# PSUM tags and slot timing of the prologue that overlaps the conditional-mix and LoRA layers with the start of attention

A Trainium2 kernel in Tile, reviewed for correctness before it was run.

## The reference

~~~python
import numpy as np
import jax
import jax.numpy as jnp
def _softmax(x, axis=-1):
    return jax.nn.softmax(x, axis=axis)
def _gelu(x):
    return jax.nn.gelu(x, approximate=True)
def _silu(x):
    return jax.nn.silu(x)
def _sigmoid(x):
    return jax.nn.sigmoid(x)
def _layernorm(x, axis=-1, eps=1e-05):
    m = jnp.mean(x, axis=axis, keepdims=True)
    v = jnp.var(x, axis=axis, keepdims=True)
    return (x - m) / jnp.sqrt(v + eps)
def _scatter_add(tgt, idx, src, axis=0):
    return tgt.at[idx].add(src)
def _segment_sum(src, seg, n):
    return jax.ops.segment_sum(src, seg, n)
kernel_name = 'mk_cond_resid_d4_seqx_r8_33adcc'
def setup_inputs(seed: int=0):
    np.random.seed(seed)
    _w = jnp.asarray
    def _rec_inputs():
        import jax
        import jax.numpy as jnp
        _rk = jax.random.key(seed)
        x = -7.109e-05 + 0.9999 * jax.random.normal(jax.random.fold_in(_rk, 1), (64, 32, 512), jnp.float32)
        _lenS = 32 - jax.random.randint(jax.random.fold_in(_rk, 7), (64,), 0, max(1, 32 // 4) + 1, jnp.int32)
        _lenS2 = 32 - jax.random.randint(jax.random.fold_in(_rk, 8), (64,), 0, max(1, 32 // 4) + 1, jnp.int32)
        itok_B_0_15 = jax.random.randint(jax.random.fold_in(_rk, 11), (64,), 0, 16, jnp.int32)
        itok_B_6_15 = jax.random.randint(jax.random.fold_in(_rk, 12), (64,), 6, 16, jnp.int32)
        itok_Bx16_0_63 = jax.random.randint(jax.random.fold_in(_rk, 13), (64, 16), 0, 64, jnp.int32)
        itok_B_207_1644 = jax.random.randint(jax.random.fold_in(_rk, 14), (64,), 207, 1645, jnp.int32)
        return (x, itok_B_0_15, itok_B_6_15, itok_Bx16_0_63, itok_B_207_1644)
    x, itok_B_0_15, itok_B_6_15, itok_Bx16_0_63, itok_B_207_1644 = _rec_inputs()
    def _L0_cond_setup():
        import jax, jax.numpy as jnp
        import numpy as np
        B, C, T = (64, 32, 512)
        S, D = (16, 32)
        key = jax.random.key(seed)
        k1, k2, k3 = jax.random.split(key, 3)
        x = jax.random.normal(k1, (B, C, T), dtype=jnp.float32)
        condition = jax.random.randint(k2, (B,), 0, S, dtype=jnp.int64)
        bound = float(np.sqrt(6.0 / C))
        weights = jax.random.uniform(k3, (S, C, D), dtype=jnp.float32, minval=-bound, maxval=bound)
        return {'x': x, 'condition': condition, 'weights': weights}
    _L0_cond_all = _L0_cond_setup()
    _L0_cond_in = {k: v for k, v in _L0_cond_all.items() if k in ('weights',)}
    del _L0_cond_all
    def _L1_cond_setup():
        import jax, jax.numpy as jnp
        import numpy as np
        B, S, D_IN, D_OUT = (4, 256, 512, 512)
        RANK, MAX_LORAS = (16, 32)
        key = jax.random.key(seed)
        ks = jax.random.split(key, 6)
        x = jax.random.normal(ks[0], (B, S, D_IN), dtype=jnp.float32)
        adapter_ids = jax.random.randint(ks[1], (B,), 0, MAX_LORAS)
        base_weight = jax.random.normal(ks[2], (D_OUT, D_IN), dtype=jnp.float32) * D_IN ** (-0.5)
        base_bias = jax.random.normal(ks[3], (D_OUT,), dtype=jnp.float32) * 0.01
        lora_A_w = jax.random.normal(ks[4], (MAX_LORAS, RANK, D_IN), dtype=jnp.float32) * D_IN ** (-0.5)
        lora_B_w = jax.random.normal(ks[5], (MAX_LORAS, D_OUT, RANK), dtype=jnp.float32) * RANK ** (-0.5)
        return {'x': x, 'adapter_ids': adapter_ids, 'base_weight': base_weight, 'base_bias': base_bias, 'lora_A_w': lora_A_w, 'lora_B_w': lora_B_w}
    _L1_cond_all = _L1_cond_setup()
    _L1_cond_in = {k: v for k, v in _L1_cond_all.items() if k in ('base_weight', 'base_bias', 'lora_A_w', 'lora_B_w')}
    del _L1_cond_all
    def _L2_cond_setup():
        import jax, jax.numpy as jnp
        import numpy as np
        B, S, HID = (4, 128, 512)
        D, HQ, HK = (128, 32, 8)
        PAGES, PSIZE, NPP = (64, 32, 16)
        THETA = 10000.0
        EPS = 1e-06
        SCALE = 1.0 / float(np.sqrt(D))
        def _rmsnorm(t, w):
            var = jnp.mean(t * t, axis=-1, keepdims=True)
            return t * jax.lax.rsqrt(var + EPS) * w
        def _rope(t, pos):
            inv_freq = 1.0 / THETA ** (jnp.arange(0, D, 2, dtype=jnp.float32) / D)
            freqs = pos[..., None].astype(jnp.float32) * inv_freq
            cos = jnp.cos(freqs)[:, :, None, :]
            sin = jnp.sin(freqs)[:, :, None, :]
            t1, t2 = (t[..., :D // 2], t[..., D // 2:])
            return jnp.concatenate([t1 * cos - t2 * sin, t2 * cos + t1 * sin], axis=-1)
        key = jax.random.key(seed)
        ks = jax.random.split(key, 10)
        x = jax.random.normal(ks[0], (B, S, HID), jnp.float32)
        Wq = jax.random.normal(ks[1], (HQ * D, HID), jnp.float32) * 0.02
        Wk = jax.random.normal(ks[2], (HK * D, HID), jnp.float32) * 0.02
        Wv = jax.random.normal(ks[3], (HK * D, HID), jnp.float32) * 0.02
        Wo = jax.random.normal(ks[4], (HID, HQ * D), jnp.float32) * 0.02
        q_norm_w = jax.random.uniform(ks[5], (D,), jnp.float32)
        k_norm_w = jax.random.uniform(ks[6], (D,), jnp.float32)
        k_cache = jax.random.normal(ks[7], (PAGES, PSIZE, HK, D), jnp.float32)
        v_cache = jax.random.normal(ks[8], (PAGES, PSIZE, HK, D), jnp.float32)
        block_table = jnp.arange(B * NPP, dtype=jnp.int32).reshape(B, NPP)
        cache_seqlens = jax.random.randint(ks[9], (B,), 0, 475).astype(jnp.int32)
        return dict(x=x, Wq=Wq, Wk=Wk, Wv=Wv, Wo=Wo, q_norm_w=q_norm_w, k_norm_w=k_norm_w, k_cache=k_cache, v_cache=v_cache, block_table=block_table, cache_seqlens=cache_seqlens)
    _L2_cond_all = _L2_cond_setup()
    _L2_cond_in = {k: v for k, v in _L2_cond_all.items() if k in ('Wq', 'Wk', 'Wv', 'Wo', 'q_norm_w', 'k_norm_w', 'k_cache', 'v_cache')}
    del _L2_cond_all
    def _L3_cond_setup():
        import jax, jax.numpy as jnp
        import numpy as np
        NUM_CONDITIONS = 16
        IN_CH = 32
        OUT_CH = 32
        B = 64
        T = 512
        key = jax.random.key(seed)
        k_x, k_w, k_c = jax.random.split(key, 3)
        x = jax.random.normal(k_x, (B, IN_CH, T), dtype=jnp.float32)
        bound = float(np.sqrt(6.0 / IN_CH))
        weights = jax.random.uniform(k_w, (NUM_CONDITIONS, IN_CH, OUT_CH), dtype=jnp.float32, minval=-bound, maxval=bound)
        condition = jax.random.randint(k_c, (B,), 0, NUM_CONDITIONS, dtype=jnp.int64)
        return {'x': x, 'weights': weights, 'condition': condition}
    _L3_cond_all = _L3_cond_setup()
    _L3_cond_in = {k: v for k, v in _L3_cond_all.items() if k in ('weights',)}
    del _L3_cond_all
    return {'x': x, 'itok_B_0_15': itok_B_0_15, 'itok_B_6_15': itok_B_6_15, 'itok_Bx16_0_63': itok_Bx16_0_63, 'itok_B_207_1644': itok_B_207_1644, 'L0_cond_weights': _L0_cond_in['weights'], 'L1_cond_base_weight': _L1_cond_in['base_weight'], 'L1_cond_base_bias': _L1_cond_in['base_bias'], 'L1_cond_lora_A_w': _L1_cond_in['lora_A_w'], 'L1_cond_lora_B_w': _L1_cond_in['lora_B_w'], 'L2_cond_Wq': _L2_cond_in['Wq'], 'L2_cond_Wk': _L2_cond_in['Wk'], 'L2_cond_Wv': _L2_cond_in['Wv'], 'L2_cond_Wo': _L2_cond_in['Wo'], 'L2_cond_q_norm_w': _L2_cond_in['q_norm_w'], 'L2_cond_k_norm_w': _L2_cond_in['k_norm_w'], 'L2_cond_k_cache': _L2_cond_in['k_cache'], 'L2_cond_v_cache': _L2_cond_in['v_cache'], 'L3_cond_weights': _L3_cond_in['weights']}
def reference(x, itok_B_0_15, itok_B_6_15, itok_Bx16_0_63, itok_B_207_1644, L0_cond_weights, L1_cond_base_weight, L1_cond_base_bias, L1_cond_lora_A_w, L1_cond_lora_B_w, L2_cond_Wq, L2_cond_Wk, L2_cond_Wv, L2_cond_Wo, L2_cond_q_norm_w, L2_cond_k_norm_w, L2_cond_k_cache, L2_cond_v_cache, L3_cond_weights):
    import jax
    import jax.numpy as jnp
    def _L0_cond_ref(x, condition, weights):
        import jax, jax.numpy as jnp
        import numpy as np
        B, C, T = (64, 32, 512)
        S, D = (16, 32)
        W = weights[condition]
        return jnp.einsum('bct,bcd->bdt', x, W)
    def _L1_cond_ref(x, adapter_ids, base_weight, base_bias, lora_A_w, lora_B_w):
        import jax, jax.numpy as jnp
        import numpy as np
        B, S, D_IN, D_OUT = (4, 256, 512, 512)
        RANK, MAX_LORAS = (16, 32)
        result = jnp.einsum('bsd,od->bso', x, base_weight) + base_bias
        A = lora_A_w[adapter_ids]
        Bw = lora_B_w[adapter_ids]
        h = jnp.einsum('bsd,brd->bsr', x, A)
        lora_out = jnp.einsum('bsr,bor->bso', h, Bw)
        result = result + lora_out
        return result.astype(x.dtype)
    def _L2_cond_ref(x, Wq, Wk, Wv, Wo, q_norm_w, k_norm_w, k_cache, v_cache, block_table, cache_seqlens):
        import jax, jax.numpy as jnp
        import numpy as np
        B, S, HID = (4, 128, 512)
        D, HQ, HK = (128, 32, 8)
        PAGES, PSIZE, NPP = (64, 32, 16)
        THETA = 10000.0
        EPS = 1e-06
        SCALE = 1.0 / float(np.sqrt(D))
        def _rmsnorm(t, w):
            var = jnp.mean(t * t, axis=-1, keepdims=True)
            return t * jax.lax.rsqrt(var + EPS) * w
        def _rope(t, pos):
            inv_freq = 1.0 / THETA ** (jnp.arange(0, D, 2, dtype=jnp.float32) / D)
            freqs = pos[..., None].astype(jnp.float32) * inv_freq
            cos = jnp.cos(freqs)[:, :, None, :]
            sin = jnp.sin(freqs)[:, :, None, :]
            t1, t2 = (t[..., :D // 2], t[..., D // 2:])
            return jnp.concatenate([t1 * cos - t2 * sin, t2 * cos + t1 * sin], axis=-1)
        bsz, seqlen, _ = x.shape
        q = jnp.einsum('bsd,ed->bse', x, Wq).reshape(bsz, seqlen, HQ, D)
        k = jnp.einsum('bsd,ed->bse', x, Wk).reshape(bsz, seqlen, HK, D)
        v = jnp.einsum('bsd,ed->bse', x, Wv).reshape(bsz, seqlen, HK, D)
        q = _rmsnorm(q, q_norm_w)
        k = _rmsnorm(k, k_norm_w)
        pos = cache_seqlens[:, None] + jnp.arange(seqlen)[None, :]
        q = _rope(q, pos)
        k = _rope(k, pos)
        L = NPP * PSIZE
        kc = k_cache[block_table].reshape(bsz, L, HK, D)
        vc = v_cache[block_table].reshape(bsz, L, HK, D)
        k_all = jnp.concatenate([kc, k], axis=1)
        v_all = jnp.concatenate([vc, v], axis=1)
        valid_c = jnp.arange(L)[None, :] < cache_seqlens[:, None]
        valid = jnp.concatenate([valid_c, jnp.ones((bsz, seqlen), dtype=bool)], axis=1)
        rep = HQ // HK
        k_all = jnp.repeat(k_all, rep, axis=2)
        v_all = jnp.repeat(v_all, rep, axis=2)
        scores = jnp.einsum('bqhd,bkhd->bhqk', q, k_all) * SCALE
        scores = jnp.where(valid[:, None, None, :], scores, -1e+30)
        probs = jax.nn.softmax(scores, axis=-1)
        o = jnp.einsum('bhqk,bkhd->bqhd', probs, v_all)
        o = o.reshape(bsz, seqlen, HQ * D)
        return jnp.einsum('bse,de->bsd', o, Wo)
    def _L3_cond_ref(x, weights, condition):
        import jax, jax.numpy as jnp
        import numpy as np
        NUM_CONDITIONS = 16
        IN_CH = 32
        OUT_CH = 32
        B = 64
        T = 512
        W = weights[condition]
        return jnp.einsum('bct,bcd->bdt', x, W)
    x = x + _L0_cond_ref(x, itok_B_0_15, L0_cond_weights)
    x = x + _L1_cond_ref(x, itok_B_6_15, L1_cond_base_weight, L1_cond_base_bias, L1_cond_lora_A_w, L1_cond_lora_B_w)
    x = x + _L2_cond_ref(x, L2_cond_Wq, L2_cond_Wk, L2_cond_Wv, L2_cond_Wo, L2_cond_q_norm_w, L2_cond_k_norm_w, L2_cond_k_cache, L2_cond_v_cache, itok_Bx16_0_63, itok_B_207_1644)
    x = x + _L3_cond_ref(x, L3_cond_weights, itok_B_0_15)
    return x
_drawn_inputs = setup_inputs
def setup_inputs(seed=0):
    import zlib
    import numpy as np
    out = dict(_drawn_inputs(seed))
    spreads = {}
    factors = {'L1_cond_base_bias': 8.0,
     'L2_cond_Wq': 4.15,
     'L2_cond_Wk': 8.0,
     'L2_cond_Wv': 8.0,
     'L2_cond_q_norm_w': 7.211,
     'L2_cond_k_norm_w': 8.0,
     'L2_cond_k_cache': 4.24}
    for name, (base, spread) in spreads.items():
        noise = np.random.default_rng([zlib.crc32(name.encode()), seed]).standard_normal(out[name].shape)
        drawn = base * np.exp(spread * noise) if base else spread * noise
        out[name] = jnp.asarray(drawn.astype(out[name].dtype))
    for name, factor in factors.items():
        out[name] = (out[name] * factor).astype(out[name].dtype)
    return out
~~~

## The kernel before

This version deadlocked:

~~~text
DeadlockException: Deadlock detected!
Tile page_rows_764 (needed by I-765, InstDMACopy from kernel.py::185) is waiting for a slot of tag 'page_rows' (without tag= or offset=, a tile's tag is its name) of pool 'start' (bufs=4); all of that tag's slots are held by page_rows_591, page_rows_631, page_rows_668, page_rows_708.
Tile rot_785 (needed by I-786, InstTensorTensor from kernel.py::285) is waiting for a slot of tag 'rot' (without tag= or offset=, a tile's tag is its name) of pool 'start' (bufs=2); all of that tag's slots are held by rot_749, rot_754.
Tile mix_ps_827 (needed by I-828, InstMatmult from kernel.py::321) is waiting for a slot of tag 'mh' of pool 'ps_a' (bufs=1); all of that tag's slots are held by h_ps_822.
If the tiles on a line above must be live at the same time, raise bufs= for their tag or give some of them another tag.
  line 1208, in kernel: with tile.TileContext(nc) as tc:
~~~

Parts that the change does not touch are left out, as marked.

~~~python
import math
from contextlib import ExitStack
import numpy as np
import concourse.bass as bass
import concourse.tile as tile
from concourse import mybir
from concourse._compat import with_exitstack
from concourse.masks import make_identity
F32 = mybir.dt.float32
I32 = mybir.dt.int32
AF = mybir.ActivationFunctionType
ALU = mybir.AluOpType
AX = mybir.AxisListType
PSUM = bass.MemoryType.PSUM
DRAM = bass.MemoryType.DRAM
SP = mybir.EngineType.SP
ENGINES = {
    mybir.EngineType.PE,
    mybir.EngineType.DVE,
    mybir.EngineType.Activation,
    mybir.EngineType.Pool,
    SP,
}
P = 128
B, S, HID = 64, 32, 512
NT = B * S // P
NB = P // S
NC = HID // P
D = 128
HK, REP = 8, 4
NPAIR = HK // 2
NG = 2
KG = HK // NG
L = 512
LA = L + S
PAGES, PSIZE = 64, 32
NPP = L // PSIZE
RANK = 16
THETA = 10000.0
EPS = 1e-6
SCALE = 1.0 / math.sqrt(D)
ROOT = math.sqrt(D)
BIG = 1e30
CUT = 9 * PSIZE
TWO_PI = 2.0 * math.pi
TWO_PI_HI = 6.28125
TWO_PI_LO = TWO_PI - TWO_PI_HI
PI_BELOW = 3.1415925
ROUND = 12582912.0
I_COND, I_ADAPT, I_POS, I_SEQ, I_TABLE = 0, NT, 2 * NT, 3 * NT, 3 * NT + B
N_INT = I_TABLE + B * NC
# ... lines 52 to 71 left out
):
# ... lines 73 to 82 left out
    const = ctx.enter_context(tc.tile_pool(name="const", bufs=1))
    dram = ctx.enter_context(tc.tile_pool(name="dram", bufs=1, space=DRAM))
    wpool = ctx.enter_context(tc.tile_pool(name="weights", bufs=1))
    small = ctx.enter_context(tc.tile_pool(name="small", bufs=4))
    ints_sb = const.tile([P, N_INT], I32, name="ints_sb")
    nc.sync.dma_start(out=ints_sb, in_=ints)
    ident = const.tile([P, P], F32, name="ident")
    make_identity(nc, ident)
    same = const.tile([P, P], F32, name="same")
# ... lines 92 to 94 left out
    lane = const.tile([P, 1], I32, name="lane")
    nc.gpsimd.iota(lane, pattern=[[0, 1]], base=0, channel_multiplier=1)
    def lanes(name, n):
        i = const.tile([P, 1], I32, name=f"{name}_i")
        f = const.tile([P, 1], F32, name=f"{name}_f")
# ... lines 100 to 103 left out
    def rows_of(pool, name, source, n, size, lanes, times=1.0, first=0.0, tag=None):
        i = pool.tile([P, n], I32, name=name, tag=tag or name)
        for c in range(0, n, 64):
            m = min(n - c, 64)
            f = small.tile([P, 64], F32, name=f"{name}_f", tag="rows_f", bufs=2)
# ... lines 109 to 117 left out
    minus_half = const.tile([P, 1], F32, name="minus_half")
    nc.gpsimd.memset(minus_half, -0.5)
    seq_f = const.tile([P, B], F32, name="seq_f")
    key_f = const.tile([P, LA], F32, name="key_f")
    def channel_diagonal(pool, table, t):
        rows = pool.tile([P, S], F32, name="mix_rows", bufs=2)
        gather(rows, table, cond_rows[:, t : t + 1])
        diag = pool.tile([P, NB, S], F32, name="mix_diag", bufs=4)
# ... lines 126 to 133 left out
    def load_kv_weights(g, kind):
        w = wpool.tile([P, NC, KG * D], F32, name=f"w{'kv'[kind]}{g}", tag=f"w{kind}")
# ... lines 136 to 141 left out
    def load_q_weights(g, k):
        w_sb["q", k] = wpool.tile([P, NC, REP * D], F32, name=f"wq{g}_{k}", tag=f"w{2 + k}")
        nc.sync.dma_start(out=w_sb["q", k], in_=wq[KG * g + k])
    def load_o_weights(k):
        tag = f"w{(1, 0, 2, 3, 4, 5, 6, 7)[k]}"
        w_sb["o", k] = wpool.tile([P, REP, HID], F32, name=f"wo{k}", tag=tag)
        nc.sync.dma_start(out=w_sb["o", k], in_=wo[k])
    x_dram = [dram.tile([P, HID], F32, name=f"x_{t}") for t in range(NT)]
    xT_dram = [dram.tile([P, NC, P], F32, name=f"xT_{t}") for t in range(NT)]
    xS_dram = [dram.tile([P, 2, NC, P], F32, name=f"xS_{p}") for p in range(NT // 2)]
    rot_dram = [dram.tile([P, 4, D], F32, name=f"rot_{t}") for t in range(NT)]
    kT_dram = [dram.tile([PAGES, D, KG * PSIZE], F32, name=f"kT_{g}") for g in range(NG)]
    v_dram = dram.tile([PAGES * PSIZE, KG * D], F32, name="v_1")
    vn_dram = [
        [dram.tile([P, KG * D], F32, name=f"vn_{g}_{t}") for t in range(NT)] for g in range(NG)
    ]
    o_dram = [
        [dram.tile([P, KG * REP, P], F32, name=f"o_{g}_{t}") for t in range(NT)] for g in range(NG)
    ]
    with ExitStack() as l2:
        proj = ExitStack()
        proj_pool = proj.enter_context(tc.tile_pool(name="proj", bufs=1, side="right"))
        first = ExitStack()
        first_pool = first.enter_context(tc.tile_pool(name="first", bufs=1, side="right"))
        start = ExitStack()
        start_pool = start.enter_context(tc.tile_pool(name="start", bufs=1, side="right"))
        front_pool = l2.enter_context(tc.tile_pool(name="front", bufs=1))
        ps_s = l2.enter_context(tc.tile_pool(name="ps_s", bufs=1, space=PSUM))
        ps_t = l2.enter_context(tc.tile_pool(name="ps_t", bufs=1, space=PSUM))
        ps_m = l2.enter_context(tc.tile_pool(name="ps_m", bufs=1, space=PSUM))
        ps_a = first.enter_context(tc.tile_pool(name="ps_a", bufs=1, space=PSUM))
        room = {}
        LAG = 2
        VLAG = LAG + 1
        SLOTS = NB * KG
# ... lines 177 to 179 left out
        class Turn:
            def __init__(self, g, c, pool, bufs):
                self.g, self.c, self.pool, self.bufs = g, c, pool, bufs
                self.first = 2 * g * PAGES * PSIZE + c * P
                self.rows = pool.tile([P, 2, 2 * D], F32, name="page_rows", bufs=bufs[0])
# ... lines 185 to 191 left out
            def turn(self):
                if self.g:
                    self.ps = room["o"].tile([P, HID], F32, name="pageT_ps", tag="o3")
                else:
                    self.ps = ps_s.tile([P, 2 * HID], F32, name="s_ps")
# ... lines 197 to 202 left out
            def keep(self):
                self.turned = self.pool.tile(
# ... lines 205 to 208 left out
                )
            def store(self):
                c = self.c
                if self.g:
# ... lines 213 to 221 left out
        def angles():
            for name, src, scale in (("q", q_norm, -SCALE * ROOT), ("k", k_norm, ROOT)):
                raw = start_pool.tile([P, 2, D // 2], F32, name=f"{name}_raw")
                nc.sync.dma_start(out=raw.rearrange("p a b -> p (a b)"), in_=across(src, D))
                for what in ("cos", "sin"):
                    norm_w[name, what] = start_pool.tile(
# ... lines 228 to 233 left out
            freq = start_pool.tile([P, D // 2], F32, name="freq")
            nc.sync.dma_start(out=freq, in_=across(inv_freq, D // 2))
            pos = start_pool.tile([P, NT], F32, name="pos")
# ... lines 237 to 240 left out
            trig = w_sb["trig"] = wpool.tile([P, 2, NT, D // 2], F32, name="trig", tag="w8")
            first_two = wpool.tile([P, 2, NT, D // 2], F32, name="angles", tag="w6")
            last_two = wpool.tile([P, 2, n], F32, name="rests", tag="w7")
# ... lines 244 to 258 left out
                yield
            def sine(i):
                nc.vector.tensor_scalar(clipped, rest, PI_BELOW, -PI_BELOW, ALU.min, ALU.max)
                nc.scalar.activation(trig[:, i].rearrange("p t f -> p (t f)"), clipped, AF.Sin)
            yield
            nc.vector.tensor_scalar(turns, flat, 1.0 / TWO_PI, ROUND, ALU.mult, ALU.add)
            yield
            nc.vector.tensor_scalar(turns, turns, ROUND, None, ALU.subtract)
            yield
            nc.vector.scalar_tensor_tensor(rest, turns, -TWO_PI_HI, flat, ALU.mult, ALU.add)
            yield
            nc.vector.scalar_tensor_tensor(rest, turns, -TWO_PI_LO, rest, ALU.mult, ALU.add)
            yield
            yield from wrap(math.pi, ALU.is_gt, -TWO_PI)
            yield from wrap(-math.pi, ALU.is_lt, TWO_PI)
            sine(1)
            yield
            nc.vector.tensor_scalar(rest, rest, 0.25 * TWO_PI, None, ALU.add)
            yield
            yield from wrap(math.pi, ALU.is_gt, -TWO_PI)
            sine(0)
        def rotary(t):
            rot = start_pool.tile([P, 4, D], F32, name="rot", bufs=2)
            for i, (name, what) in enumerate(
                (("q", "cos"), ("q", "sin"), ("k", "cos"), ("k", "sin"))
            ):
                nc.vector.tensor_tensor(
                    rot[:, i, :].rearrange("p (a b) -> p a b", a=2),
                    w_sb["trig"][:, ("cos", "sin").index(what), t, :]
                    .unsqueeze(1)
                    .to_broadcast([P, 2, D // 2]),
                    norm_w[name, what],
                    ALU.mult,
                )
            rot_of[t] = rot
        def store_rotary(t):
            nc.sync.dma_start(out=rot_dram[t], in_=rot_of.pop(t))
        class First:
            def __init__(self, t):
                self.t = t
                self.x = first_pool.tile([P, HID], F32, name="x_sb", bufs=5)
                nc.sync.dma_start(out=self.x, in_=x[t * P : (t + 1) * P, :])
            def fetch(self):
                self.rows = first_pool.tile([P, S], F32, name="mix_rows", bufs=2)
                gather(self.rows, w0, cond_rows[:, self.t : self.t + 1])
                if self.t % 2 == 0:
                    at = slice(self.t // 2, self.t // 2 + 1)
                    lora["a"] = first_pool.tile([P, HID], F32, name="a_rows")
                    gather(lora["a"], lora_a, lora["rows"][:, at])
                    lora["b"] = first_pool.tile([P, HID], F32, name="b_rows", bufs=2)
                    gather(lora["b"], lora_b, lora["rows"][:, at])
                self.b_rows = lora["b"]
            def diagonal(self):
                self.diag = first_pool.tile([P, NB, S], F32, name="mix_diag", bufs=2)
                nc.vector.tensor_tensor(
                    self.diag,
                    self.rows.unsqueeze(1).to_broadcast([P, NB, S]),
                    same.rearrange("p (j c) -> p j c", j=NB),
                    ALU.mult,
                )
            def mix(self):
                self.ps = ps_a.tile([P, HID], F32, name="mix_ps", tag="mh")
                nc.tensor.matmul(
                    self.ps,
                    lhsT=self.diag.rearrange("p j c -> p (j c)"),
                    rhs=self.x,
                    start=True,
                    stop=True,
                )
            def add(self):
                nc.vector.tensor_tensor(self.x, self.ps, self.x, ALU.add)
            def bias(self):
                nc.gpsimd.tensor_tensor(self.x, self.x, lora["bias"], ALU.add)
            def turn(self, src, name, tag):
                self.ps_of_turn = ps_a.tile([P, NC, P], F32, name=f"{name}_ps", tag=tag)
                for c in range(NC):
                    nc.tensor.transpose(
                        self.ps_of_turn[:, c, :], src[:, c * P : (c + 1) * P], ident
                    )
            def turn_a(self):
                self.turn(lora["a"], "aT", "to")
            def keep_a(self):
                lora["aT"] = first_pool.tile([P, NC, P], F32, name="aT")
                nc.scalar.copy(lora["aT"], self.ps_of_turn)
            def turn_x(self):
                self.turn(self.x, "x1T", "tx")
            def keep_x(self):
                self.xT = first_pool.tile([P, NC, P], F32, name="x1T", bufs=2)
                nc.scalar.copy(self.xT, self.ps_of_turn)
            def ranks(self):
                self.h = ps_a.tile([P, P], F32, name="h_ps", tag="mh")
                for c in range(NC):
                    nc.tensor.matmul(
                        self.h,
                        lhsT=lora["aT"][:, c, :],
                        rhs=self.xT[:, c, :],
                        start=(c == 0),
                        stop=(c == NC - 1),
                    )
            def own_ranks(self):
                self.hT = first_pool.tile([P, P], F32, name="hT", bufs=2)
                nc.vector.tensor_tensor(self.hT, self.h, lora["mask"][self.t % 2], ALU.mult)
            def linear(self, chunks):
                if chunks[0] == 0:
                    self.ps = ps_a.tile([P, HID], F32, name="l1_ps", tag="l")
                for c in chunks:
                    nc.tensor.matmul(
                        self.ps,
                        lhsT=self.xT[:, c, :] if c < NC else self.hT,
                        rhs=lora["base"][:, c, :] if c < NC else self.b_rows,
                        start=(c == 0),
                        stop=(c == NC),
                    )
            def turn_out(self):
                self.turn(self.x, "x2T", "to")
            def keep_out(self):
                p, i = divmod(self.t, 2)
                pool = first_pool if p else proj_pool
                name = "ab"[i]
                self.x2T = pool.tile([P, NC, P], F32, name=f"x_{name}")
                nc.scalar.copy(self.x2T, self.ps_of_turn)
                if p == 0:
                    pair_of[0].x[name] = self.x2T
            def sums(self):
                p = self.t // 2
                pool = first_pool if p else proj_pool
                a, b = first_of[self.t - 1].x2T, self.x2T
                s = pool.tile([P, NC, P], F32, name="x_12")
                nc.vector.tensor_tensor(s[:, lo], b[:, lo], b[:, hi], ALU.add)
                nc.vector.tensor_tensor(s[:, hi], s[:, lo], a[:, lo], ALU.subtract)
                r = pool.tile([P, NC, P], F32, name="x_34")
                nc.vector.tensor_tensor(r[:, lo], a[:, lo], b[:, lo], ALU.subtract)
                nc.vector.tensor_tensor(r[:, hi], a[:, hi], s[:, hi], ALU.subtract)
                self.s = s, r
                if p == 0:
                    pair_of[0].x["12"], pair_of[0].x["34"] = s, r
            def store_x(self):
                nc.sync.dma_start(out=x_dram[self.t], in_=self.x)
            def store(self):
                nc.sync.dma_start(out=xT_dram[self.t], in_=self.x2T)
            def store_sums(self):
                for i in (0, 1):
                    nc.sync.dma_start(out=xS_dram[self.t // 2][:, i], in_=self.s[i])
        lora = {}
        last_scores = []
        class Step:
            def __init__(self, s):
                self.g, self.t = steps[s]
                self.qT = {}
        class Pair:
            def __init__(self, i):
                self.g, p = divmod(i, NT // 2)
# ... lines 411 to 418 left out
            def load(self, name):
# ... lines 420 to 425 left out
                self.x[name] = proj_pool.tile([P, NC, P], F32, name=f"x_{name}")
                nc.sync.dma_start(out=self.x[name], in_=src)
            def load_rotary(self):
                for i, step in enumerate(self.steps):
                    step.rot = proj_pool.tile([P, 4, D], F32, name=f"rot_{i}")
                    nc.sync.dma_start(out=step.rot, in_=rot_dram[step.t])
        class Plain:
# ... lines 433 to 435 left out
            def project(self, c):
                if c == 0:
                    self.ps = ps_m.tile([P, HID], F32, name="proj_ps", tag="m")
# ... lines 439 to 445 left out
            def take_values(self):
                self.v = proj_pool.tile([P, KG * D], F32, name="v_rows")
# ... lines 448 to 450 left out
            def take_keys(self, norm):
                norm.raw = proj_pool.tile([P, REP, D], F32, name="raw", bufs=6)
                nc.scalar.copy(norm.raw, self.ps.rearrange("p (h d) -> p h d", h=REP))
        def block_sum(b, what):
# ... lines 455 to 457 left out
            if what != 3 and w_sb["sum", what] is None:
                w_sb["sum", what] = wpool.tile(
# ... lines 460 to 476 left out
        class Block:
            ORDER = (
# ... lines 479 to 488 left out
            def project(self, i, c):
                x, half, w = self.ORDER[i]
                if c == 0:
                    self.ps = ps_m.tile([P, HID], F32, name="proj_ps", tag="m")
# ... lines 493 to 499 left out
            def new(self):
                return proj_pool.tile([P, REP, D], F32, name="raw", bufs=6)
# ... lines 502 to 505 left out
            def take(self, i, norm):
# ... lines 507 to 520 left out
                elif i == 5:
                    self.add(self.v, self.v)
                    norm.raw = self.v
                    self.add(self.u, self.u)
                else:
                    self.add(self.u, self.u)
                    norm.raw = self.u
        class Norm:
            def __init__(self, pair, i, k=None):
                self.i, self.step, self.k = i, pair_of[pair].steps[i], k
            def squares(self):
                self.ss = small.tile([P, REP], F32, name="ss")
                sq = proj_pool.tile([P, REP, D], F32, name="sq", tag="sq", bufs=2)
# ... lines 534 to 537 left out
            def power(self):
                nc.vector.tensor_scalar(self.ss, self.ss, D * EPS, None, ALU.add)
                self.rstd = small.tile([P, REP], F32, name="rstd")
# ... lines 541 to 547 left out
            def straight(self):
                which = 2 if self.k is None else 0
                self.a = proj_pool.tile([P, REP, D], F32, name="rot_a", bufs=2)
                nc.vector.tensor_tensor(
# ... lines 552 to 556 left out
            def swapped(self):
                which = 3 if self.k is None else 1
                self.b = proj_pool.tile([P, REP, D], F32, name="rot_b", tag="sq", bufs=2)
                half = D // 2
# ... lines 561 to 571 left out
            def turn(self):
                if "o" in room:
                    self.tp = room["o"].tile([P, REP, P], F32, name="head_ps", tag="o3")
                else:
                    self.tp = ps_t.tile([P, REP, P], F32, name="head_ps", tag="t")
                for h in range(REP):
                    nc.tensor.transpose(self.tp[:, h, :], self.a[:, h, :], ident)
            def keep(self):
                if self.k is None:
                    dst = front_pool.tile([P, NB, KG, S], F32, name="kT_new", bufs=3)
                    self.step.kT_new = dst
                else:
                    dst = front_pool.tile(
# ... lines 585 to 591 left out
        class Unit:
            def __init__(self, u):
# ... lines 594 to 598 left out
                self.kT = room["kT"].tile([P, NPP + 1, KG, PSIZE], F32, name="kT")
# ... lines 600 to 614 left out
            def fetch_values(self):
                at = slice(self.b * NC + len(self.v), self.b * NC + len(self.v) + 1)
                v = room["v"].tile([P, KG * D], F32, name="v_sb", bufs=8)
                if self.g:
                    gather(v, v_dram[:, :], rows["v"][:, at])
                else:
                    by_pair = kv_cache.rearrange("r (w f) -> (r w) f", w=2)
                    for i in (0, 1):
                        gather(v[:, i * 2 * D : (i + 1) * 2 * D], by_pair, rows["pair", i][:, at])
                self.v.append(v)
            def mask(self):
                self.pen = room["attn"].tile([P, LA], F32, name="pen")
# ... lines 627 to 629 left out
            def fetch_new(self):
                self.v_new = room["v"].tile([P, D], F32, name="v_new", bufs=3)
# ... lines 632 to 637 left out
            def begin(self):
# ... lines 639 to 642 left out
                self.new = room["attn"].tile([P, KG, S], F32, name="p_new")
                self.sm, self.total, self.pT, self.o_ps = {}, {}, {}, {}
            def scores(self, k):
                q = step_of[self.s].qT[k][:, self.j].rearrange("p h s -> p (h s)")
                ps = ps_s.tile([P, 2 * HID], F32, name="s_ps")
# ... lines 648 to 655 left out
                sm = self.sm[k] = room["attn"].tile([P, LA], F32, name="sm", bufs=3)
                top = small.tile([P, 1], F32, name="top")
# ... lines 658 to 667 left out
                total = self.total[k] = small.tile([P, 1], F32, name="total")
                nc.scalar.activation(sm, sm, AF.Exp, bias=top, scale=-1.0, accum_out=total)
            def divide(self, k):
                sm = self.sm[k]
                share = small.tile([P, 1], F32, name="share")
# ... lines 673 to 675 left out
            def flip_new(self):
                if last_scores:
                    ps = last_scores.pop()[:, :P]
                else:
                    ps = ps_s.tile([P, 2 * HID], F32, name="s_ps")[:, :P]
                nc.tensor.transpose(ps, self.new.rearrange("p k s -> p (k s)"), ident)
                self.pT_new = room["attn"].tile([P, P], F32, name="pT_new")
                nc.scalar.copy(self.pT_new, ps)
            def flip(self, k):
                ps = ps_t.tile([P, NC, P], F32, name="pT_ps", tag="t")
                for c in range(NC):
                    nc.tensor.transpose(ps[:, c, :], self.sm[k][:, c * P : (c + 1) * P], ident)
                pT = self.pT[k] = room["attn"].tile([P, NC, P], F32, name="pT")
                nc.vector.tensor_copy(pT, ps)
            def values(self, k):
                if k == 0:
                    self.o_three = room["o"].tile([P, KG - 1, HID], F32, name="o_ps", tag="o")
                    self.o_ps = {i: self.o_three[:, i, :P] for i in range(KG - 1)}
                elif k == KG - 1:
                    self.o_ps[k] = room["o"].tile([P, HID], F32, name="o_ps3", tag="o3")[:, :P]
# ... lines 696 to 713 left out
            def finish(self):
                if self.j == 0:
                    oT_of[self.s] = room["attn"].tile([P, KG * REP, P], F32, name="oT", bufs=1)
# ... lines 717 to 725 left out
                )
            def store(self):
                nc.sync.dma_start(out=o_dram[self.g][self.t], in_=oT_of.pop(self.s))
        plan = {}
        def at(slot, where, do, *args):
            plan.setdefault((slot, where), []).append((do, args))
        def run(slot, where):
            for do, args in plan.pop((slot, where), ()):
                do(*args)
        step_of, pair_of, unit_of, turn_of, first_of = {}, {}, {}, {}, {}
        oT_of, rot_of, rows = {}, {}, {}
        pieces = []
# ... lines 738 to 752 left out
        def begin_norm(slot, norm):
            at(slot, "act", norm.squares)
            at(slot + 1, "power", norm.power)
            for piece in (norm.scale, norm.straight, norm.swapped, norm.sum):
                pieces.append((slot + 2, piece, norm if piece == norm.sum else None))
        def begin_plain(pair, i, kind, slots):
            part = Plain(pair, i, kind)
# ... lines 760 to 762 left out
            if kind:
                at(last, "act", part.take_values)
                at(last, "store", part.store_values)
            else:
                norm = Norm(pair, i)
                at(last, "act", part.take_keys, norm)
                at(last, "pe", begin_norm, last, norm)
        def begin_block(pair, b, slots):
            block = Block(pair, b)
            for i in range(7):
# ... lines 773 to 776 left out
                if i in (1, 4, 5, 6):
                    norm = Norm(pair, i // 5, 2 * b + (i in (4, 5)))
                    at(last, "pe", begin_norm, last, norm)
                at(last, "act" if i == 0 else "dve", block.take, i, norm)
                busy[last] = busy.get(last, 0) + (0, 1, 1, 1, 1, 2, 1)[i]
        def call(table, key, name, *args):
            getattr(table[key], name)(*args)
        def make(table, key, what, *args, **kw):
            table[key] = what(*args, **kw)
        WINDOW = 2 * SLOTS
        AHEAD = 1
        n_pairs = len(steps) // 2
        for i in range(n_pairs):
            home = WINDOW * (i - 1) - AHEAD
            g, p = divmod(i, NT // 2)
            if i == 0:
                at(home - 11, "fetch", make, pair_of, 0, Pair, 0)
            for w, name in ((23, "a"), (27, "12"), (30, "34"), (31, "b")):
                if i + 1 < n_pairs:
                    if name == "a":
                        at(home + w, "store", make, pair_of, i + 1, Pair, i + 1)
                    at(home + w, "store", call, pair_of, i + 1, "load", name)
            at(home + 6, "fetch", call, pair_of, i, "load_rotary")
            w = home
            for kind, j, slots in (
# ... lines 802 to 805 left out
            ):
                slots = [home + w for w in slots]
                at(slots[0], "fetch", begin_plain, i, j, kind, slots)
            for b, slots in enumerate(
                (
                    (11, 11, 12, 13, 14, 14, 15, 16, 17, 17, 18, 19, 20, 20),
                    (21, 22, 23, 23, 24, 25, 26, 26, 27, 28, 29, 29, 30, 31),
                )
            ):
                slots = [home + w for w in slots]
                at(slots[0], "fetch", begin_block, i, b, slots)
            if p == 0:
                sums = [(b, what) for b in (0, 1) for what in (3, 2, 1)] + [(0, 4), (1, 4)]
                for w, one in enumerate(sums):
                    at(home + 4 + w, "dve", block_sum, *one)
            if p == NT // 2 - 1:
                last = g == NG - 1
                if last:
                    loads = [(load_o_weights, k) for k in range(2 * KG)]
                else:
                    loads = [(load_kv_weights, g + 1, k) for k in (1, 0)]
                    loads += [(load_q_weights, g + 1, k) for k in range(KG)]
                for w, load in zip((6, 11, 21, 21, 32, 32, 32, 32), loads):
                    at(home + w, "fetch", *load)
        n = KG * len(units)
        begin = -WINDOW - AHEAD - 11
        ready = -6
        for t in range(NT):
            home = -WINDOW - AHEAD - 7 + 2 * t
            f = [first_of, t]
            at(max(begin, home - 5), "fetch", make, *f, First, t)
            at(max(begin, home - 5), "pool", call, *f, "fetch")
            at(home - 2, "dve", call, *f, "diagonal")
            at(home - 1, "pe", call, *f, "mix")
            at(home - 1, "dve", call, *f, "add")
            if t % 2 == 0:
                at(home - 1, "turn", call, *f, "turn_a")
                at(home - 1, "keep", call, *f, "keep_a")
            at(home, "turn", call, *f, "turn_x")
            at(home, "keep", call, *f, "keep_x")
            at(home + 1, "pool", call, *f, "bias")
            at(home + 1, "pe", call, *f, "ranks")
            at(home + 1, "dve", call, *f, "own_ranks")
            at(home + 2, "pe", call, *f, "linear", (0, 1, 2))
            at(home + 3, "pe", call, *f, "linear", (3, 4))
            at(home + 3, "dve", call, *f, "add")
            at(home + 4, "store", call, *f, "store_x")
            at(home + 4, "turn", call, *f, "turn_out")
            at(home + 4, "keep", call, *f, "keep_out")
            at(home + 5, "store", call, *f, "store")
            if t % 2:
                at(home + 5, "dve", call, *f, "sums")
                at(home + 6, "store", call, *f, "store_sums")
            home = SLOTS * t + 9
            turning.add(home)
            at(home - 6, "fetch", lambda t: make(turn_of, t, Turn, 1, t, room["pages"], (1, 1)), t)
            at(home, "turn", call, turn_of, t, "turn")
            at(home, "keep", call, turn_of, t, "keep")
            at(home + 1, "store", call, turn_of, t, "store")
        for c in range(NT):
            home = -27 + c
            key = -1 - c
            at(max(begin + 1, home - 5), "fetch", make, turn_of, key, Turn, 0, c, start_pool, (4, 2))
            at(home, "turn", call, turn_of, key, "turn")
            at(home, "keep", call, turn_of, key, "keep")
            at(home + 1, "store", call, turn_of, key, "store")
            at(begin + 11 + c // 2, "dve", rotary, c)
            at(begin + 12 + c // 2, "store", store_rotary, c)
        for u in range(len(units)):
            at(KG * (u - 1) if u else ready, "fetch", make, unit_of, u, Unit, u)
            at(KG * (u - 1) + 1 if u else -1, "pool", call, unit_of, u, "mask")
            for c in range(NC):
                at(KG * u - 1 + c, "pool", call, unit_of, u, "fetch_values")
            at(KG * u - 1, "fetch", call, unit_of, u, "fetch_new")
            at(KG * u - 2, "act", call, unit_of, u, "begin")
        def second_rows():
            rows["v"] = rows_of(const, "v_rows", table, B * NC, PSIZE, lane32_f, tag="rows_0")
        at(n // 2 - 2, "dve", second_rows)
        early = {}
        o_pools = []
        def fetch_o(name, g, t):
            o = o_pools[0].tile([P, KG * REP, P], F32, name="o_in", tag=name)
            nc.sync.dma_start(out=o, in_=o_dram[g][t])
            early[name] = o
        def third_weights(k):
            dst = w_sb["o", k][:, :, HID // 2 :]
            nc.vector.tensor_tensor(dst, w_sb["o", KG + k][:, :, HID // 2 :], dst, ALU.subtract)
        def early_sums(i):
            a11, a12, a21, a22 = (early[f"a{i}"] for i in (11, 12, 21, 22))
            if i == 0:
                early["s3"] = wpool.tile([P, KG * REP, P], F32, name="s3", tag="w8")
            dst, a, op, b = (
                (early["s3"], a11, ALU.subtract, a21),
                (a21, a21, ALU.add, a22),
                (a11, a21, ALU.subtract, a11),
                (a12, a12, ALU.subtract, a11),
            )[i]
            nc.vector.tensor_tensor(dst, a, b, op)
        def early_product(name, o, first, half, i):
            if i == 0:
                early[name] = ps_m.tile([P, HID], F32, name="proj_ps", tag="m")[:, : HID // 2]
            nc.tensor.matmul(
                early[name],
                lhsT=early[o][:, i, :],
                rhs=w_sb["o", first + i // REP][:, i % REP, half * HID // 2 : (half + 1) * HID // 2],
                start=(i == 0),
                stop=(i == KG * REP - 1),
            )
        def early_keep(name):
            ps = early[name]
            early[name] = o_pools[0].tile([P, HID // 2], F32, name=f"{name}_first")
            nc.scalar.copy(early[name], ps)
        home = n - 24
        for j, (name, o, k, half) in enumerate(
            (("p1", "a11", 0, 0), ("p2", "a12", KG, 0), ("p7", "s3", 0, 1))
        ):
            for i in range(KG * REP):
                at(home + 8 * j + i // 2, "pe", early_product, name, o, k, half, i)
            at(home + 8 * j + 7, "act", early_keep, name)
        for k in range(KG):
            at(home + 8 + k, "dve", third_weights, k)
        for i, w in enumerate((5, 13, 15, 17)):
            at(home + w, "dve", early_sums, i)
        def slot(i):
            run(i, "fetch")
            run(i, "pool")
            new, k = None, i % KG
            if 0 <= i < n:
                new = unit_of[i // KG]
# ... lines 935 to 944 left out
            if i >= VLAG:
                old = unit_of[(i - VLAG) // KG]
                old.values((i - VLAG) % KG)
                if (i - VLAG) % KG == KG - 1:
                    old.values_new()
                    at(i, "act", old.finish)
                    if old.j == NB - 1:
                        at(i + 1, "store", old.store)
            if new:
                new.divide(k)
# ... lines 955 to 958 left out
            run(i, "act")
            run(i, "store")
        with tc.manual_schedule(engines=ENGINES):
            adapt_sb = first_pool.tile([P, NT // 2], I32, name="adapt_sb")
# ... lines 963 to 971 left out
            lora["rows"] = rows_of(first_pool, "lora_rows", adapt_sb, NT // 2, RANK, lane16_f)
            slot(begin)
            lora["base"] = first_pool.tile([P, NC, HID], F32, name="base_sb")
            nc.sync.dma_start(out=lora["base"], in_=base_w)
            lora["bias"] = first_pool.tile([P, HID], F32, name="bias_sb")
            nc.sync.dma_start(out=lora["bias"], in_=across(base_b, HID))
            lora["mask"] = []
            for i in (0, 1):
                mask_i = first_pool.tile([P, P], I32, name=f"mask_i{i}")
# ... lines 981 to 983 left out
                low = small.tile([P, P], F32, name="mask_low", bufs=1)
                mask = first_pool.tile([P, P], F32, name=f"lora_mask{i}")
# ... lines 986 to 993 left out
            for i in range(begin + 1, begin + 11):
                slot(i)
                for _ in range(2 if i < begin + 6 else 1):
                    next(more, None)
                if i == begin + 1:
                    for k in range(KG):
                        load_q_weights(0, k)
                if i == begin + 5:
                    nc.vector.tensor_copy(seq_f, ints_sb[:, I_SEQ : I_SEQ + B])
                    key_i = start_pool.tile([P, LA], I32, name="key_i")
# ... lines 1004 to 1013 left out
            for i in range(begin + 11, n + VLAG):
                if i == ready - 1:
                    start.close()
                    room["kT"] = l2.enter_context(tc.tile_pool(name="kT", bufs=2))
                if i == -2:
                    first.close()
                    pages = ExitStack()
                    room["pages"] = pages.enter_context(
                        tc.tile_pool(name="pages", bufs=1, side="right")
                    )
                    room["v"] = l2.enter_context(tc.tile_pool(name="v", bufs=2))
                    room["attn"] = l2.enter_context(tc.tile_pool(name="attn", bufs=2))
                    room["o"] = l2.enter_context(tc.tile_pool(name="ps_o", bufs=1, space=PSUM))
                if i == SLOTS * NT + 8:
                    pages.close()
                if i == n - 27:
                    assert not pieces
                    proj.close()
                    o_pools.append(
                        ctx.enter_context(tc.tile_pool(name="o_first", bufs=1, side="right"))
# ... lines 1034 to 1038 left out
                slot(i)
            run(n + VLAG, "store")
        assert not plan and not pieces, plan
    with ExitStack() as l3:
        sums = l3.enter_context(tc.tile_pool(name="sums", bufs=1))
        pool = l3.enter_context(tc.tile_pool(name="out", bufs=1))
        psum = l3.enter_context(tc.tile_pool(name="out_ps", bufs=2, space=PSUM))
        HALF = HID // 2
# ... lines 1047 to 1049 left out
        def new_block(name):
            w = sums.tile([P, KG, REP, HALF], F32, name=name)
# ... lines 1052 to 1055 left out
        def product(o, w):
            ps = psum.tile([P, HID], F32, name="out_ps", tag="p", bufs=6)
# ... lines 1058 to 1070 left out
        def mixed(t, x3, diag):
            ps = psum.tile([P, HID], F32, name="mix_ps")
# ... lines 1073 to 1075 left out
            y = pool.tile([P, HID], F32, name="y", bufs=2)
            add(y, ps, x3)
            nc.sync.dma_start(out=out[t * P : (t + 1) * P, :], in_=y)
        with tc.manual_schedule(engines=ENGINES):
            waiting = []
            for pair in range(NT // 2):
                t = 2 * pair
                names = ("a11", "a12", "a21", "a22")
                if pair:
                    a11, a12, a21, a22 = [
                        (pool if pair % 2 and name < "a2" else o_pools[0]).tile(
# ... lines 1087 to 1092 left out
                    s3 = wpool.tile([P, KG * REP, P], F32, name="s3", tag="w8")
                else:
                    a11, a12, a21, a22 = [early[name] for name in names]
                x3 = [pool.tile([P, HID], F32, name="x3", bufs=4) for _ in (0, 1)]
                for i in (0, 1):
                    nc.sync.dma_start(out=x3[i], in_=x_dram[t + i])
                if pair:
                    p_1 = product(a11, w11)
                    p1 = pool.tile([P, HALF], F32, name="p1")
# ... lines 1102 to 1110 left out
                    p_3 = product(a12, w22)
                else:
                    p1, p_2, p_7 = early["p1"], early["p2"], early["p7"]
                    p_3 = product(a12, w22)
# ... lines 1115 to 1121 left out
                p17 = pool.tile([P, HALF], F32, name="p17")
# ... lines 1123 to 1158 left out
):
# ... lines 1160 to 1202 left out
    args = [
        nc.dram_tensor(k, v.shape, mybir.dt.from_np(v.dtype), kind="ExternalInput").ap()
        for k, v in arrays.items()
    ]
    args.append(nc.dram_tensor("out", (B * S, HID), F32, kind="ExternalOutput").ap())
# ... lines 1208 to 1212 left out
~~~

## The change

The kernel runs the first two layers (channel mix and base plus LoRA linear) as a software pipeline of `First` objects inside the negative slots of the attention schedule, next to the page transposes and the rotary tables. The revision gives `mix_ps` its own PSUM bank and lets `h_ps` share the `tx` bank with the transpose of x, whose lifetimes alternate. It fetches the first four page tiles early and the others one slot after a buffer is freed. It also stores each rotary table in the slot that computes it, so that each buffer is released before its next writer in program order.

~~~diff
--- before.py
+++ after.py
@@ -316,9 +316,9 @@
                     same.rearrange("p (j c) -> p j c", j=NB),
                     ALU.mult,
                 )
             def mix(self):
-                self.ps = ps_a.tile([P, HID], F32, name="mix_ps", tag="mh")
+                self.ps = ps_a.tile([P, HID], F32, name="mix_ps", tag="mix")
                 nc.tensor.matmul(
                     self.ps,
                     lhsT=self.diag.rearrange("p j c -> p (j c)"),
                     rhs=self.x,
@@ -345,9 +345,9 @@
             def keep_x(self):
                 self.xT = first_pool.tile([P, NC, P], F32, name="x1T", bufs=2)
                 nc.scalar.copy(self.xT, self.ps_of_turn)
             def ranks(self):
-                self.h = ps_a.tile([P, P], F32, name="h_ps", tag="mh")
+                self.h = ps_a.tile([P, P], F32, name="h_ps", tag="tx")
                 for c in range(NC):
                     nc.tensor.matmul(
                         self.h,
                         lhsT=lora["aT"][:, c, :],
@@ -864,14 +864,14 @@
             at(home + 1, "store", call, turn_of, t, "store")
         for c in range(NT):
             home = -27 + c
             key = -1 - c
-            at(max(begin + 1, home - 5), "fetch", make, turn_of, key, Turn, 0, c, start_pool, (4, 2))
+            at(home - 3 if c > 3 else begin + 2, "fetch", make, turn_of, key, Turn, 0, c, start_pool, (4, 2))
             at(home, "turn", call, turn_of, key, "turn")
             at(home, "keep", call, turn_of, key, "keep")
             at(home + 1, "store", call, turn_of, key, "store")
             at(begin + 11 + c // 2, "dve", rotary, c)
-            at(begin + 12 + c // 2, "store", store_rotary, c)
+            at(begin + 11 + c // 2, "store", store_rotary, c)
         for u in range(len(units)):
             at(KG * (u - 1) if u else ready, "fetch", make, unit_of, u, Unit, u)
             at(KG * (u - 1) + 1 if u else -1, "pool", call, unit_of, u, "mask")
             for c in range(NC):
~~~

## The check

The check is the build for the chip, then a run in the instruction-level simulator with its race detector on. The run must end, and the outputs must be finite and agree with the reference within bounds. The ways it can end:

A. it passes
B. a data race: two accesses to the same memory (SBUF, PSUM or DRAM) that nothing orders, a PSUM bank conflict among them
C. a semaphore race: a wait that different increments can meet, or an increment or clear that is not ordered with a wait and can change what the wait sees
D. deadlock or hang: instructions wait on each other for ever, whether the build finds the cycle, the simulator stops, or the run times out
E. NaN or inf turns up in an output or on the way
F. wrong values: finite, but they differ from the reference by more than the check allows
G. a read of memory that was never written or still holds another tile's data, or an access out of bounds
H. the build refuses the kernel: no space, an operand or instruction that the hardware rules do not allow, or a check of the builder such as low-precision accumulation
I. the chip stops the program with an error

## The review, before the run

Constants: `SLOTS`=16, `WINDOW`=32, `begin`=-44. `First(t)` has home = -40+2t. Inside `manual_schedule`, a tag is safe if each new tile's first write follows the last access of the tile it replaces.

**The three reported waits**
- `page_rows`, 4 buffers: tiles 0–3 load in slot -42. Tile c>3 loads at home-3, and tile c-4 is turned at home-4. Closed.
- `rot`, 2 buffers: two tables are written in "dve" and stored in the same slot's "store", which runs last. The next pair comes one slot later. Closed.
- `mix`: written and read in slot home-1, next written at home+1. Closed.
- `tx`: `x1T_ps` is written and read in slot home. `h_ps` is written and read in home+1, and the next `x1T_ps` comes in home+2. Closed.

**PSUM.** The `ps_a` tags are mix, tx, to and l: four banks. `s_ps` takes two, `t` one and `m` one. The total is 8, the number of 2 KiB banks the Trainium skill's "PSUM — Partial Sum Buffer" page gives. SBUF sizes do not change.

**Other First buffers**
- `x_sb`, 5 buffers: last used at home+4; tile t+5 loads at home+5. Safe.
- `mix_rows`, 2 buffers: read at home-2, replaced at home-1. Safe.
- `x1T`, `hT`, `mix_diag`, `x_a`/`x_b` and the sums all nest.
- `turned`, 2 buffers: stored at home+1, replaced at home+2. Safe.
- `b_rows`, 2 buffers: the gather for t+4 is issued at home_t+3, while t+1 still reads the old tile at home_t+5. Pool stalls for two slots. `bias(t+1)` is queued ahead of that gather, and the visible PE work up to the release needs nothing later from Pool. This is a stall, not a visible cycle. The old version got through several of these before it stopped.

**The place of least trust: `lora["a"]`.** `fetch` rebinds a shared dictionary entry: `lora["a"] = first_pool.tile([P, HID], F32, name="a_rows")`. It is scheduled by `at(max(begin, home - 5), "pool", call, *f, "fetch")`. The consumer is `self.turn(lora["a"], "aT", "to")`, scheduled by `at(home - 1, "turn", call, *f, "turn_a")`.

The next even tile has home_t+4, so its fetch falls in slot home_t+4-5 = home_t-1. That is exactly the slot of `turn_a(t)`. `slot` begins with `run(i, "fetch")` and `run(i, "pool")`, so the rebinding comes before any "turn".

For t=0: `fetch(0)` is in slot -44, and `turn_a(0)` is in slot -41. `fetch(2)` is at max(-44, -41) = -41, in "pool". `turn_a(0)` therefore transposes the A rows of tiles 2 and 3. The first `a_rows` tile is never read.

The same happens for t = 2, 4, …, 12. Only t=14 has no successor and sees its own rows. `keep_a` then gives `ranks` an `aT` belonging to batches eight places later, for token tiles 0 to 13.

`b_rows` escapes because `fetch` captures it in `self.b_rows`; A is not captured. Tile cannot detect this. The dependency it tracks is on the tile actually passed, which is written and ordered, so nothing hangs or races. With one buffer, the unread tile is simply released after its gather.

Size of the error: after layer 0, x has variance near 3. A scales by 512^-0.5 and B by 16^-0.5, so the LoRA term also has variance near 3 and is a large part of x2. Adapter ids span 6–15, so only about one batch in ten matches by chance. The wrong x2 feeds the residual and q, k and v. All values stay finite.

**Remaining doubts.** The elided Norm and Block code could use Pool during a `b_rows` stall, and slots after -27 were never reached by the old build. That leaves some chance of another deadlock.

Chances: A 3%, B 1%, C 1%, D 10%, E 1%, F 80%, G 1%, H 3%, I 0%.

Forecast: F.

## The result

The version gave wrong values.

~~~text
output 0 (64, 32, 512): relative error 1.087e+00 (under 2e-2 is asked for); farthest at (31, 4, 432): -30.07704734802246 for 41.12711715698242
~~~

## The repair

A later version passed the same check. Against the failing version:

~~~diff
--- before.py
+++ after.py
@@ -828,19 +828,19 @@
                 for w, load in zip((6, 11, 21, 21, 32, 32, 32, 32), loads):
                     at(home + w, "fetch", *load)
         n = KG * len(units)
         begin = -WINDOW - AHEAD - 11
         ready = -6
         for t in range(NT):
             home = -WINDOW - AHEAD - 7 + 2 * t
             f = [first_of, t]
             at(max(begin, home - 5), "fetch", make, *f, First, t)
-            at(max(begin, home - 5), "pool", call, *f, "fetch")
+            at(max(begin, home - 4), "pool", call, *f, "fetch")
             at(home - 2, "dve", call, *f, "diagonal")
             at(home - 1, "pe", call, *f, "mix")
             at(home - 1, "dve", call, *f, "add")
             if t % 2 == 0:
                 at(home - 1, "turn", call, *f, "turn_a")
                 at(home - 1, "keep", call, *f, "keep_a")
             at(home, "turn", call, *f, "turn_x")
             at(home, "keep", call, *f, "keep_x")
             at(home + 1, "pool", call, *f, "bias")
~~~

## Why

The fault is a shared name that is rebound before its reader looks it up. `fetch` binds a new tile on every even `t`: `lora["a"] = first_pool.tile([P, HID], F32, name="a_rows")`. The reader looks the name up only when it runs: `self.turn(lora["a"], "aT", "to")`.

With `WINDOW` = 32 and `AHEAD` = 1, `home` is -40 + 2t and `begin` is -44. `turn_a(t)` is planned at home - 1. `fetch` for the next even tile, whose home is 4 higher, is planned at `max(begin, home - 5)`. That is also home_t - 1. For t = 0, both fall in slot -41.

`slot` starts with `run(i, "fetch")` and `run(i, "pool")`, so every "pool" call comes before any "turn" call of the slot. `fetch(2)` rebinds `lora["a"]`, and `turn_a(0)` then transposes the rows gathered for tiles 2 and 3. The same happens up to t = 12. `turn_a(14)` has no later even fetch and sees its own rows.

A tile holds `NB` = 4 batches, and one set of `a_rows` serves two tiles. Batches 0 to 55 therefore use the A rows of the batch eight places later. `self.b_rows` and `self.rows` are stored on the object, so B and the mix weights stay right.

The tool's farthest point, `(31, 4, 432)`, fits. Batch 31 is in tile 31 // 4 = 7, which uses the `aT` kept at t = 6. `turn_a(6)` is in slot -29, and so was `fetch(8)`. The wrong LoRA term enters x2, which feeds the residual, the attention and the last mix. The exact figure of 1.087 is not derived here.

Nothing else objects. The tile actually passed is written, and its read is ordered after its gather. The unread tile is simply given up.

The repair is one line. `fetch` now runs at `max(begin, home - 4)`. The next even tile's fetch then falls in slot home_t, one after `turn_a(t)`; for t = 0 that is -40 against -41. `lora["a"]` still names the right tile when it is read, and the gather into the single `a_rows` buffer follows the last read in code order. This cures the fault. The line is the only difference from the failing version, and the later version passed.

The same line also moves the `mix_rows` and `b_rows` gathers by a slot. `mix_rows` is still in time, since `diagonal` is at home - 2. The `b_rows` gather for t + 4 is now at home_t + 4, still one slot ahead of tile t + 1's last `linear`, and that did no harm.

The lines of the reviewed change have nothing to do with the wrong values. These are the `mix` and `tx` tags, the `page_rows` times and the `store_rotary` slot. The `fetch` line was already the same in the version that deadlocked, where no values were compared.

The order of "pe" and "keep" inside `slot` is in lines left out. It matters because `ranks(t + 1)` and `keep_a(t + 2)` share slot home_t + 3, and `keep_a` rebinds `lora["aT"]`. If "keep" came first, the odd tiles up to 13 would still use wrong rows after the repair. The passing run indicates that it does not.

Keeping the tile as `self.a` would mend the binding too. It would leave the next gather ahead of `turn_a` on a tag with one buffer (not run).

## On a chip

Yes: a chip would transpose the same wrong rows, and this fault would raise no error, because the operand of the transpose is chosen while the kernel is built. This rests on the code; no run on a chip is shown.

## The review in hindsight

The review named the fault and the letter. The deciding step was to put the two calls into one slot by arithmetic ("That is exactly the slot of `turn_a(t)`") and then read the phase order at the top of `slot`. It also looked past the changed lines to a line that the change does not touch, and saw that B escapes because it is captured while A is not.

One gap is real. Its list of First buffers leaves out `aT`, which is shared through `lora` in the same way: `ranks(t + 1)` and `keep_a(t + 2)` share a slot. The order of those two phases is in lines left out, so the review could have named it as a doubt. Its 10% for another deadlock rested on left-out code that might use Pool during a `b_rows` stall and on slots that the old build never reached; the failing run got through both.

## What to carry to other kernels

In a software pipeline planned by slots, check each shared name that is looked up late. The next producer's call must come after the last consumer's call in program order, and the order of phases within one slot counts. Tile orders accesses to the tile that is passed; it cannot tell that the wrong tile was passed. When a change removes a deadlock, review the whole path it opens, since code that was never compared with the reference may hold an older fault.
